# A change to a kernel

A Trainium2 kernel in raw Bass. Each change is traced through the code before it is run; then its result is given, and at the end why.

## The inputs

From the reference program:

~~~python
kernel_name = 'mk_decoder_preln_d2_seqx_r4_8694d9'
~~~

The reference program's inputs, by name, type and shape:

~~~text
x: float32 [8, 256, 256]
ctx_2048: float32 [8, 256, 512]
mask_BxS2_fk1: float32 [8, 256]
mask_BxS2_if0: int32 [8, 256]
L0_attn_Wq: float32 [256, 256]
L0_attn_Wk: float32 [256, 256]
L0_attn_Wv: float32 [256, 256]
L0_attn_Wo: float32 [256, 256]
L0_attn_bo: float32 [256]
L0_xattn_W_src: float32 [512, 512]
L0_xattn_b_src: float32 [512]
L0_xattn_W_tgt: float32 [256, 256]
L0_xattn_b_tgt: float32 [256]
L0_xattn_W_out: float32 [256, 512]
L0_xattn_b_out: float32 [256]
L0_ffn_w_router: float32 [256, 8]
L0_ffn_b_router: float32 [8]
L0_ffn_w1: float32 [8, 256, 1024]
L0_ffn_b1: float32 [8, 1024]
L0_ffn_w2: float32 [8, 1024, 256]
L0_ffn_b2: float32 [8, 256]
L1_attn_Wq: float32 [256, 256]
L1_attn_Wk: float32 [256, 256]
L1_attn_Wv: float32 [256, 256]
L1_attn_Wo: float32 [256, 256]
L1_xattn_W_in: float32 [256, 256]
L1_xattn_b_in: float32 [256]
L1_xattn_g_res: float32 [256]
L1_xattn_g_init: float32 [512]
L1_ffn_gate_w: float32 [8, 256]
L1_ffn_gate_b: float32 [8]
L1_ffn_expert_w: float32 [8, 256, 256]
L1_ffn_expert_b: float32 [8, 256]
~~~

## The kernel

This version passes the check below. Parts that the changes do not touch are left out, as marked.

~~~python
from contextlib import ExitStack
import concourse.bass as bass
from concourse import mybir
F32 = mybir.dt.float32
BF16 = mybir.dt.bfloat16
I32 = mybir.dt.int32
U32 = mybir.dt.uint32
ALU = mybir.AluOpType
ACT = mybir.ActivationFunctionType
X = mybir.AxisListType.X
P = 128
NB = 8
# ... lines 13 to 17 left out
CT = DC // P
# ... lines 19 to 24 left out
RH, RD = 16, 16
GH = 4
TOPK = 13
# ... lines 28 to 33 left out
        self.sem, self.per = sem, per
# ... lines 35 to 38 left out
    def __init__(self, sems, per, first=0):
        self.sems, self.per, self.first = sems, per, first
# ... lines 41 to 43 left out
class OwnSignal:
    def __init__(self, sem, per):
        self.sem, self.per = sem, per
    def __call__(self, b, j=None):
        return self.sem, b[1] * self.per + (self.per if j is None else j)
class OwnHalfSignal:
    def __init__(self, sems, per):
        self.sems, self.per = sems, per
    def __call__(self, b, j=None):
        return self.sems[b[1]], self.per if j is None else j
def finish(eng, own):
    for s in own:
        for sem, count in [(s.sem, 2 * s.per)] if isinstance(s, OwnSignal) else [(x, s.per) for x in s.sems]:
            eng.wait_ge(sem, count)
            eng.sem_clear(sem)
# ... lines 59 to 63 left out
        def sb(name, shape, dt=F32):
            return ctx.enter_context(nc.sbuf_tensor(name, shape, dt))
        def sem(name):
            return ctx.enter_context(nc.semaphore(name))
# ... lines 68 to 104 left out
def norm_stats(dve, x, stats, mv, var, got, b, scale_add=(1.0, LN_EPS)):
# ... lines 106 to 112 left out
    dve.tensor_scalar(var[h][:, :], mv[h][:, :, 1], *scale_add, ALU.mult, ALU.add).then_inc(got["var"].sem, 1)
def norm_apply(dve, x, xn, mv, rstd, got, b):
    h = b[1]
    dve.wait_ge(*got["rstd"](b))
    for t in range(TB):
        dve.tensor_scalar(xn[h][:, t, :], x(t), mv[h][:, t, 0:1], rstd[h][:, t:t + 1],
                          ALU.subtract, ALU.mult).then_inc(got["xn"].sem, 1)
# ... lines 120 to 126 left out
def layer0(nc, a, g, used):
    with ExitStack() as ctx:
        def sb(name, shape, dt=F32):
            return ctx.enter_context(nc.sbuf_tensor(name, shape, dt))
        def sb2(name, shape, dt=F32):
            return [sb(f"{name}{h}", shape, dt) for h in range(2)]
        def sem(name):
            used.append(ctx.enter_context(nc.semaphore(name)))
            return used[-1]
        def sig(name, per):
            return Signal(sem(name), per)
        def turns(name, per):
            return HalfSignal([sem(f"{name}{h}") for h in range(2)], per)
        dve_own, late_own, early_own = [], [], []
        idle_r, idle_nr, idle_sr = OwnSignal(sem("pool_idle"), 1), OwnSignal(sem("pool_idle_early"), 1), OwnSignal(sem("pool_idle_slots"), 1)
        def own(name, per):
            dve_own.append(OwnSignal(sem(name), per))
            return dve_own[-1]
        def late(name, per):
            late_own.append(OwnSignal(sem(name), per))
            return late_own[-1]
        def own_turns(name, per):
            dve_own.append(OwnHalfSignal([sem(f"{name}{h}") for h in range(2)], per))
            return dve_own[-1]
        def early(name, per):
            early_own.append(OwnSignal(sem(name), per))
# ... lines 153 to 172 left out
        before = sb("before", [P, P])
# ... lines 174 to 176 left out
        mhalf = sb("mhalf", [P, TB])
# ... lines 178 to 190 left out
        src = sb2("src", [P, CT, S])
# ... lines 192 to 235 left out
        sc_psum, smax_r, nmax_r = turns("scores_psum", 4), own_turns("smax_r", 4), turns("nmax_r", 4)
        pexp, pT_psum, pT_a, pT_v = turns("pexp", 4 * GH), turns("probsT_psum", 4), turns("probsT_act", 4), turns("probsT_dve", 4)
        den_r, pnorm = own_turns("den_r", 4), turns("probs_normed", 4)
# ... lines 239 to 282 left out
        def _(sp):
            def load_src(n, h):
                sp.dma_start(src[h][:, :, :], a["ctxT"][bass.ds(n * DC, DC), :].rearrange("(c p) s -> p c s", p=P)).then_inc(src_in.sems[h], 16)
# ... lines 286 to 307 left out
        def _(pool):
            pool.memset(zeros[:, :], 0.0).then_inc(s_zero, 1)
            pool.memset(mhalf[:, :], -0.5).then_inc(s_set, 1)
# ... lines 311 to 321 left out
            def power(N, b):
                pool.wait_ge(*N["var"](b))
                pool.tensor_tensor(rstd[b[1]][:, :], var[b[1]][:, :], mhalf[:, :], ALU.pow).then_inc(N["rstd"].sem, 1)
            def plus_lin_bias(b):
                x = x_all[:, bass.ds(tile_of(b), TB), :]
                pool.wait_ge(*N1["xn"](b))
                pool.tensor_tensor(idle[:, b[1]:b[1] + 1], mhalf[:, 0:1], mhalf[:, 0:1], ALU.add).then_inc(idle_nr.sem, 1)
                pool.tensor_tensor(x, x, lin_b[:, :].unsqueeze(1).broadcast_to([P, TB, D]), ALU.add).then_inc(xb1.sem, 1)
            def to_slots(b):
# ... lines 331 to 334 left out
                pool.tensor_tensor(idle[:, 4 + h:5 + h], mhalf[:, 0:1], mhalf[:, 0:1], ALU.add).then_inc(idle_sr.sem, 1)
# ... lines 336 to 341 left out
            def body(i, first_turn, last_turn):
# ... lines 343 to 345 left out
                if not first_turn:
                    for b in last:
                        to_slots(b)
                    finish(pool, [idle_sr])
                for b in B:
# ... lines 351 to 353 left out
                    for t in range(TB):
                        pool.tensor_tensor(xv[h][:, t, :], vb[h][:, t, :], mask_col[h][:, t:t + 1].broadcast_to([P, D]),
                                           ALU.mult).then_inc(xv_r.sem, 1)
                for b in B:
                    x = x_all[:, bass.ds(tile_of(b), TB), :]
                    pool.wait_ge(*N2["xn"](b))
                    pool.tensor_tensor(idle[:, 2 * 1 + b[1]:2 * 1 + b[1] + 1], mhalf[:, 0:1], mhalf[:, 0:1], ALU.add).then_inc(idle_r.sem, 1)
                    pool.tensor_tensor(x, x, out_b[:, :].unsqueeze(1).broadcast_to([P, TB, D]), ALU.add).then_inc(xb2.sem, 1)
# ... lines 362 to 366 left out
                if not last_turn:
                    for b in after:
                        plus_lin_bias(b)
                    finish(pool, [idle_nr])
                finish(pool, [idle_r])
# ... lines 372 to 375 left out
            finish(pool, [idle_nr])
# ... lines 377 to 386 left out
        def _(act):
# ... lines 388 to 393 left out
            def evac(out, psum, waits, done):
                for w in waits:
                    act.wait_ge(*w)
                act.activation(out, psum, ACT.Copy).then_inc(done, 1)
# ... lines 398 to 405 left out
            def body(i, first_turn):
# ... lines 407 to 417 left out
                for b in B:
# ... lines 419 to 423 left out
                    for t in range(TB):
                        act.activation(v_lin[h][:, t, :], bank[h][2 + t][:, D:2 * D], ACT.Copy).then_inc(vlin_r.sem, 1)
# ... lines 426 to 434 left out
                def exps(b, ch):
# ... lines 436 to 441 left out
                exps(*steps[0])
                for n, (b, ch) in enumerate(steps):
                    evac(probsT[b[1]][:, 0, :], bank[b[1]][0][:, :], [pT_psum(b, ch + 1)], pT_a.sems[b[1]])
                    if n + 1 < len(steps):
                        exps(*steps[n + 1])
# ... lines 447 to 451 left out
            act.activation(identb[:, :], identf[:, :], ACT.Copy).then_inc(s_cast, 1)
            act.activation(beforeb[:, :], before[:, :], ACT.Copy).then_inc(s_cast, 1)
# ... lines 454 to 462 left out
        def _(pe):
# ... lines 464 to 486 left out
            def source_keys(b, k, c):
                h = b[1]
                for q in range(CT):
                    last = pe.matmul(bank[h][k][:, c * S:(c + 1) * S], src_w[:, q, c * P:(c + 1) * P], src[h][:, q, :],
# ... lines 491 to 493 left out
            def source_values(b, t):
                h = b[1]
                for q in range(CT):
                    last = pe.matmul(bank[h][3][:, t * D:(t + 1) * D], src[h][:, q, t * P:(t + 1) * P], src_w[:, q, D:2 * D],
# ... lines 498 to 500 left out
            def body(i, first_turn, last_turn):
# ... lines 502 to 638 left out
                for n, (b, ch) in enumerate(steps):
# ... lines 640 to 674 left out
        def _(dve):
# ... lines 676 to 680 left out
            def logits(b):
                h = b[1]
                dve.wait_ge(*lg_psum(b))
                dve.tensor_tensor(logit[h][:, :, :], bank[h][0][:, 0:TB * NE].rearrange("p (t e) -> p t e", t=TB),
                                  router_b[:, :].unsqueeze(1).broadcast_to([P, TB, NE]), ALU.add).then_inc(lg_r.sem, 1)
            def choose(b):
# ... lines 687 to 693 left out
                dve.tensor_scalar(ntop[h][:, :], top[h][:, :, 0], -1.0, None, ALU.mult).then_inc(ntop_r.sem, 1)
# ... lines 695 to 702 left out
                dve.tensor_tensor(ohb[h][:, :, :], oneh[h][:, :, 0, :], oneh[h][:, :, 1, :], ALU.add).then_inc(ohb_r.sem, 1)
            def slots_taken(b):
                h = b[1]
                dve.wait_ge(*cnt_psum(b))
                dve.tensor_tensor(taken[h][:, :, :], bank[h][0][:, 0:TB * NE].rearrange("p (t e) -> p t e", t=TB),
                                  carry[:, :].unsqueeze(1).broadcast_to([P, TB, NE]), ALU.add).then_inc(taken_r.sem, 1)
                dve.wait_ge(*taken_r(b))
                dve.tensor_tensor(carry[:, :], carry[:, :], bank[h][0][:, 2 * NE:3 * NE], ALU.add).then_inc(carry_r.sem, 1)
                dve.wait_ge(*carry_r(b))
            def places(b):
                h = b[1]
                for t in range(TB):
                    dve.tensor_tensor(posm[h][:, t, :, :], oneh[h][:, t, :, :], taken[h][:, t, :].unsqueeze(1).broadcast_to([P, 2, NE]),
                                      ALU.mult).then_inc(posm_r.sem, 1)
                dve.wait_ge(*posm_r(b))
                dve.tensor_reduce(pos[h][:, :, :], posm[h][:, :, :, :], X, ALU.add).then_inc(pos_r.sem, 1)
                dve.wait_ge(*pos_r(b))
                dve.tensor_scalar(keep[h][:, :, :], pos[h][:, :, :], float(CAP), None, ALU.is_lt).then_inc(route_r.sem, 1)
                dve.tensor_scalar(over[h][:, :, :], pos[h][:, :, :], float(CAP), 4.0 * NE * CAP, ALU.is_ge, ALU.mult).then_inc(route_r.sem, 1)
                dve.tensor_scalar(posc[h][:, :, :], pos[h][:, :, :], float(CAP - 1), None, ALU.min).then_inc(route_r.sem, 1)
                dve.wait_ge(*route_r(b, 3))
                dve.scalar_tensor_tensor(rowf[h][:, :, :], topf[h][:, :, :], float(CAP), posc[h][:, :, :], ALU.mult, ALU.add).then_inc(route_r.sem, 1)
                dve.wait_ge(*route_r(b, 4))
                dve.tensor_tensor(slotf[h][:, :, :], rowf[h][:, :, :], over[h][:, :, :], ALU.add).then_inc(route_r.sem, 1)
# ... lines 727 to 731 left out
                dve.tensor_tensor(wk[h][:, :, :], tope[h][:, :, 0:2], keep[h][:, :, :], ALU.mult).then_inc(wgt_r.sem, 1)
                dve.wait_ge(*wgt_r(b, 2))
                dve.tensor_tensor(wk[h][:, :, :], wk[h][:, :, :], ws[h][:, :].unsqueeze(2).broadcast_to([P, TB, 2]), ALU.mult).then_inc(wgt_r.sem, 1)
                dve.wait_ge(*wgt_r(b, 3))
                dve.tensor_reduce(ws[h][:, :], wk[h][:, :, :], X, ALU.add).then_inc(wgt_r.sem, 1)
# ... lines 737 to 741 left out
                dve.tensor_tensor(g["choice_w"][:, bass.ds(tile_of(b), TB), :], wk[h][:, :, :],
                                  ws[h][:, :].unsqueeze(2).broadcast_to([P, TB, 2]), ALU.mult).then_inc(route_r.sem, 1)
            def keys_out(b, k):
                h = b[1]
                dve.wait_ge(*xk_psum(b))
                for c in range(DT):
                    dve.tensor_scalar(kraw[h][:, c, :], bank[h][k][:, c * S:(c + 1) * S], key_b[:, c:c + 1], None, ALU.add).then_inc(kraw_r.sem, 1)
            def masked_keys(b):
# ... lines 750 to 752 left out
                dve.tensor_tensor(xk[h][:, :, :], kraw[h][:, :, :], mask_row[h][:, :].unsqueeze(1).broadcast_to([P, DT, S]),
                                  ALU.mult).then_inc(xk_r.sem, DT)
            def values_out(b):
                h = b[1]
                dve.wait_ge(*xv_psum(b))
                dve.tensor_tensor(vb[h][:, :, :], bank[h][3][:, :].rearrange("p (t d) -> p t d", t=TB),
                                  val_b[:, :].unsqueeze(1).broadcast_to([P, TB, D]), ALU.add).then_inc(vb_r.sem, 1)
            def body(i, first_turn, last_turn):
# ... lines 761 to 771 left out
                for b in B:
# ... lines 773 to 779 left out
                    dve.tensor_scalar(qrec[h][:, :], qrec[h][:, :], 0.25 / D, None, ALU.mult).then_inc(rec_r.sem, 1)
# ... lines 781 to 783 left out
                for b in B:
                    h = b[1]
                    dve.wait_ge(*kvo_psum(b))
                    for d in range(DT):
                        dve.tensor_scalar(kvo[h][:, d, :], bank[h][3][:, d * D:(d + 1) * D], krec[h][:, d:d + 1], None,
                                          ALU.mult).then_inc(kvo_r.sem, 1)
# ... lines 790 to 792 left out
                for b in B:
                    h = b[1]
                    dve.wait_ge(*mask_in(b))
                    dve.tensor_scalar(mask_bias[h][:, :], mask_row[h][:, :], 0.0, NEG, ALU.is_equal, ALU.mult).then_inc(mb_r.sem, 1)
                for b in B:
# ... lines 798 to 801 left out
                    for t in range(TB):
                        dve.scalar_tensor_tensor(xt(b)(t), bank[h][1][:, t * D:(t + 1) * D], qrec[h][:, t:t + 1], xt(b)(t),
                                                 ALU.mult, ALU.add).then_inc(x1.sem, 1)
# ... lines 805 to 817 left out
                for b in B:
                    h = b[1]
                    dve.wait_ge(*xq_psum(b))
                    for c in range(DT):
                        dve.scalar_tensor_tensor(xq[h][:, c, :], bank[h][1][:, c * S:(c + 1) * S], tgt_b[:, c:c + 1], mask_row[h][:, :],
                                                 ALU.add, ALU.mult).then_inc(xq_r.sem, 1)
                if not first_turn:
                    values_out(B[1])
                def maxima(b, ch):
# ... lines 827 to 832 left out
                    dve.tensor_scalar(nmax[h][:, ch, :], smax[h][:, ch, :], -XD ** -0.5, None, ALU.mult).then_inc(nmax_r.sems[h], 1)
                def normed(b, ch):
# ... lines 835 to 838 left out
                    for j in range(GH):
                        last = dve.tensor_scalar(probs[h][:, j, :], probs[h][:, j, :], den[h][:, ch, j:j + 1], None, ALU.mult)
# ... lines 841 to 844 left out
                for n, (b, ch) in enumerate(steps):
# ... lines 846 to 859 left out
                if not last_turn:
# ... lines 861 to 864 left out
                    finish(dve, early_own)
                def after_sources(b):
# ... lines 867 to 870 left out
                    dve.tensor_tensor(x, bank[h][1][:, :].rearrange("p (t d) -> p t d", t=TB), x, ALU.add).then_inc(x2.sem, TB)
# ... lines 872 to 880 left out
                finish(dve, dve_own)
                if not first_turn:
                    finish(dve, late_own)
# ... lines 884 to 887 left out
            finish(dve, early_own)
# ... lines 889 to 897 left out
def experts(nc, a, g, used):
    with ExitStack() as ctx:
        def sb(name, shape, dt=F32):
            return ctx.enter_context(nc.sbuf_tensor(name, shape, dt))
        def sb2(name, shape, dt=F32):
            return [sb(f"{name}{h}", shape, dt) for h in range(2)]
        def sem(name):
            used.append(ctx.enter_context(nc.semaphore(name)))
            return used[-1]
        def sig(name, per):
            return Signal(sem(name), per)
        def turns(name, per):
            return HalfSignal([sem(f"{name}{h}") for h in range(2)], per)
# ... lines 911 to 918 left out
        g_init, mhalf = sb("g_init", [P, D]), sb("mhalf_m", [P, TB])
# ... lines 920 to 934 left out
        h_psum, h_r = turns("hidden_psum", FT), turns("hidden_r", FT)
# ... lines 936 to 981 left out
        def _(pool):
            pool.memset(mhalf[:, :], -0.5).then_inc(s_set, 1)
# ... lines 984 to 992 left out
            def power(b):
                pool.wait_ge(*ms_r(b))
                pool.tensor_tensor(rrms[b[1]][:, :], msq[b[1]][:, :], mhalf[:, :], ALU.pow).then_inc(rr_r.sem, 1)
# ... lines 996 to 1007 left out
        def _(act):
# ... lines 1009 to 1013 left out
            act.activation(uptob[:, :, :], upto[:, :, :], ACT.Copy).then_inc(s_cast, 1)
            with act.Fori(0, PAIRS) as i:
# ... lines 1016 to 1026 left out
                for b in B:
                    act.wait_ge(*st_psum(b))
                    act.activation(state[b[1]][:, :, :].rearrange("p t d -> p (t d)"), bank[b[1]][3][:, :], ACT.Copy).then_inc(st_r.sem, 1)
        @block.tensor
        def _(pe):
            with pe.Fori(0, PAIRS) as i:
                B = [(i, 0), (i, 1)]
                for b in B:
                    h = b[1]
                    pe.wait_ge(*rows_in(b))
                    for c in range(DT):
                        for t, (s0, n) in enumerate(SLOTS):
# ... lines 1039 to 1074 left out
                for b in B:
                    h = b[1]
                    for t, (s0, n) in enumerate(SLOTS):
# ... lines 1078 to 1095 left out
        def _(dve):
            dve.wait_ge(g["s_l1"], g["n_l1"])
            with dve.Fori(0, PAIRS) as i:
# ... lines 1099 to 1106 left out
                for b in B:
# ... lines 1108 to 1111 left out
                    dve.tensor_tensor_scan(ends[h][:, :], lensf[h][:, :], zero[:, :], -1.0, ALU.add, ALU.add).then_inc(ends_r.sem, 1)
                    dve.wait_ge(*ends_r(b, 2))
                    dve.tensor_scalar(wrap[h][:, :], ends[h][:, :], 0.0, float(S), ALU.is_lt, ALU.mult).then_inc(ends_r.sem, 1)
                    dve.wait_ge(*ends_r(b, 3))
                    dve.tensor_tensor(ends[h][:, :], ends[h][:, :], wrap[h][:, :], ALU.add).then_inc(ends_r.sem, 1)
# ... lines 1117 to 1122 left out
                    for t in range(TB):
                        dve.tensor_scalar(edge[h][:, t, :], ones[:, :], hits[h][:, t:t + 1], None, ALU.mult).then_inc(edge_r.sem, 1)
                for b in B:
                    h = b[1]
                    dve.wait_ge(*sq_r(b))
                    dve.tensor_scalar(msq[h][:, :], ssum[h][:, :], 1.0 / DC, 1e-5, ALU.mult, ALU.add).then_inc(ms_r.sem, 1)
                for b in B:
                    h = b[1]
                    dve.wait_ge(*cs_psum(b))
                    dve.tensor_scalar(plug[h][:, :], bank[h][3][:, 0:S], -1.0, 0.0, ALU.add, ALU.max).then_inc(plug_r.sem, 1)
# ... lines 1133 to 1135 left out
                for b in B:
                    h = b[1]
                    dve.wait_ge(*rr_r(b))
                    for t in range(TB):
                        dve.scalar_tensor_tensor(u[h][:, t, :], patch[h][:, t, 0:D], rrms[h][:, t:t + 1], g_init[:, :],
                                                 ALU.mult, ALU.mult).then_inc(u_r.sem, 1)
                for b in B:
                    h = b[1]
                    dve.wait_ge(*out_sent(b, 0))
                    for t, (s0, n) in enumerate(SLOTS):
                        dve.wait_ge(*o_psum(b, t + 1))
                        dve.tensor_tensor(outr[h][0:n, t, :], bank[h][t][0:n, 0:D], b2[h][0:n, :], ALU.add).then_inc(o_r.sem, 1)
                for b in B:
                    h = b[1]
                    dve.wait_ge(*dp_psum(b))
                    dve.tensor_tensor(g["depool_all"][:, bass.ds(tile_of(b), TB), :], bank[h][3][:, :].rearrange("p (t d) -> p t d", t=TB),
                                      g["b_in"][:, :].unsqueeze(1).broadcast_to([P, TB, D]), ALU.add).then_inc(dp_done.sems[h], 1)
def layer1(nc, a, g, used):
    with ExitStack() as ctx:
        def sb(name, shape, dt=F32):
            return ctx.enter_context(nc.sbuf_tensor(name, shape, dt))
        def sb2(name, shape, dt=F32):
            return [sb(f"{name}{h}", shape, dt) for h in range(2)]
        def sem(name):
            used.append(ctx.enter_context(nc.semaphore(name)))
            return used[-1]
        def sig(name, per):
            return Signal(sem(name), per)
        def turns(name, per):
            return HalfSignal([sem(f"{name}{h}") for h in range(2)], per)
        dve_own, early_own = [], []
        idle_r, idle_gr = OwnSignal(sem("pool_idle_b"), 1), OwnSignal(sem("pool_idle_gather"), 1)
        def own(name, per):
            dve_own.append(OwnSignal(sem(name), per))
            return dve_own[-1]
        def own_turns(name, per):
            dve_own.append(OwnHalfSignal([sem(f"{name}{h}") for h in range(2)], per))
            return dve_own[-1]
        def early(name, per):
            early_own.append(OwnSignal(sem(name), per))
            return early_own[-1]
        def norm_signals(name, own=own):
            return {"stats": own(name + "_stats", TB), "mv": own(name + "_mv", TB), "var": sig(name + "_var", 1),
                    "rstd": sig(name + "_rstd", 1), "xn": sig(name + "_xn", TB), "xt": sig(name + "_xt_psum", 1),
                    "xts": sig(name + "_xt", DT)}
        bank, x_all, identf, identb = g["bank"], g["x_all"], g["identf"], g["identb"]
        NG = RH // GH
        NT = 2 * GH
        W1, W0 = GH * S, GH * P
        SPAN = [(k * S, S) if k < GH else (W1 + (k - GH) * P, P) for k in range(NT)]
        causal, causalb = sb("causal", [P, P]), sb("causalb", [P, P], BF16)
        mhalf = sb("mhalf_b", [P, TB])
        rows_i, wts = sb2("rows_i", [P, TB * 2], U32), sb2("wts", [P, TB, 2])
        got = sb2("got", [P, TB * 2, D])
        stats, mv = sb2("stats_b", [P, TB, 6]), sb2("mv_b", [P, TB, 2])
        var, rstd = sb2("var_b", [P, TB]), sb2("rstd_b", [P, TB])
        xn, xnT = sb2("xn_b", [P, TB, D]), sb2("xnT_b", [P, DT * S])
        qk, turned = sb2("qk", [P, TB, 512]), sb2("turned", [P, TB, 512])
        shared = sb2("shared", [P, 2 * (W1 + W0)])
        roped = [shared[h][:, 0:TB * 2 * RH * 32].rearrange("p (t a c) -> p t a c", t=TB, a=2 * RH) for h in range(2)]
        vals = sb2("vals", [P, TB, RH, 32])
        qkT = sb2("qkT", [P, NG, 2, S])
        top1, top2 = sb2("top1", [P, NT, 8]), sb2("top2", [P, NT, 8])
        nmax = sb2("nmax_b", [P, NT])
        rest, keptT = [x[:, 0:W1 + W0] for x in shared], [x[:, W1 + W0:2 * (W1 + W0)] for x in shared]
        exps, kept = sb2("exps", [P, W1 + W0]), sb2("kept", [P, W1 + W0])
# ... lines 1202 to 1207 stand in the diff
        gl, gtop, ngt = sb2("gl", [P, NE]), sb2("gtop", [P, 8]), sb2("ngt", [P, 1])
        ge, gates, gsum = sb2("ge", [P, NE]), sb2("gates", [P, NE]), sb2("gsum", [P, 1])
        NH = 3
        hid = [[sb(f"hid_b{h}{k}", [P, 512])[:, :] for k in range(NH - 1)] + [turned[h][:, 1, :]] for h in range(2)]
        acc, y = [turned[h][:, 0, :] for h in range(2)], sb2("y", [P, TB, D])
        idle_vr = own("dve_idle", NG)
        s_half, s_zero, s_set, s_const, s_cast = sem("minus_half_set"), sem("pads_zeroed"), sem("b_memsets_done"), sem("causal_loaded"), sem("causal_cast")
        idx_r, wts_r = sig("rows_i_r", 1), early("wts_r", 1)
        got_in = g["got_in"]
        comb = early("combined", 2 * TB)
        N4, N5, N6 = norm_signals("n4", early), norm_signals("n5"), norm_signals("n6")
        qk_psum, v_psum, qk_r, v_r = sig("qk_psum", TB), sig("v_psum", 1), sig("qk_r", TB), sig("v_r", TB)
        rope_a, rope_r = own("rope_parts", TB * 3), sig("roped_r", TB)
        qkT_psum, qkT_r = sig("qkT_psum", NG), sig("qkT_r", NG)
        sc_psum = turns("scores_b_psum", NG)
# ... lines 1223 to 1230 stand in the diff
        aT_psum, aT_r, ao_psum, x4 = sig("attT_psum", 1), sig("attT_r", 1), sig("att_out_psum", 1), own("x4_ready", 1)
        xd, win_psum, x5 = sig("x_plus_depool", 1), sig("win_psum", 1), own("x5_ready", 1)
        pb_r, gl_psum, gl_r = sig("pooled_bcast", DT), sig("gate_psum", 1), own("gl_r", 1)
        gtop_r, ngt_r, ge_r, gm_r = own("gtop_r", 1), sig("ngt_r", 1), sig("gate_exp", 1), own("gates_r", 4)
        e_psum, e_r, acc_r = turns("expert_psum", NE), turns("expert_gelu", NE), turns("acc_r", NE)
        f_psum, y_r = sig("final_psum", 1), HalfSignal([sem(f"y_r{h}") for h in range(2)], 1, 1)
        y_out = HalfSignal([sem(f"y_stored{h}") for h in range(2)], 16, 1)
        EXPERTS = [(0, 0), (1, 0), (2, 0)] + [x for e in range(3, NE) for x in ((e - 3, 1), (e, 0))] + [(e, 1) for e in range(NE - 3, NE)]
        block = ctx.enter_context(nc.Block())
        @block.sync
        def _(sp):
            sp.dma_start(causal[:, :], a["c_causal"]).then_inc(s_const, 16)
            for h in range(2):
                sp.sem_inc(y_out.sems[h], y_out.first)
                sp.sem_inc(y_r.sems[h], y_r.first)
            with sp.Fori(0, PAIRS) as i:
                for b in [(i, 0), (i, 1)]:
                    h = b[1]
                    sp.wait_ge(*y_r(b))
                    sp.dma_start(a["out"][bass.ds((i * 2 + h) * S, S), :].rearrange("(t p) d -> p t d", p=P), y[h][:, :, :]).then_inc(y_out.sems[h], 16)
            for h in range(2):
                sp.wait_ge(*y_out((PAIRS - 1, h)))
        @block.gpsimd
        def _(pool):
            pool.memset(mhalf[:, :], -0.5).then_inc(s_half, 1)
            pool.wait_ge(s_half, 1)
            def gather(b):
                h = b[1]
                pool.wait_ge(*idx_r(b))
                pool.tensor_tensor(idle[:, h:h + 1], mhalf[:, 0:1], mhalf[:, 0:1], ALU.add).then_inc(idle_gr.sem, 1)
                for k in range(2 * TB):
                    pool.indirect_dma_start(
                        out=got[h][:, k, :], out_offset=None, in_=g["expert_rows"],
                        in_offset=bass.IndirectOffsetOnAxis(ap=rows_i[h][:, k:k + 1], axis=0),
                        bounds_check=NE * CAP - 1, oob_is_err=False).then_inc(got_in.sems[h], 16)
            for h in range(2):
                gather((0, h))
            pool.memset(ones[:, :], 1.0).then_inc(s_set, 1)
            for h in range(2):
                pool.memset(shared[h][:, :], 0.0).then_inc(s_set, 1)
                pool.memset(vals[h][:, :, :, RD:32], 0.0).then_inc(s_zero, 1)
            pool.wait_ge(s_zero, 2)
            for h in range(2):
                pool.memset(vals[h][:, :, :, RD], 1.0).then_inc(s_set, 1)
            pool.wait_ge(s_set, 5)
            def power(v, out, waits, done, b):
                pool.wait_ge(*waits)
                pool.tensor_tensor(out[b[1]][:, :], v[b[1]][:, :], mhalf[:, :], ALU.pow).then_inc(done, 1)
            def body(i, last_turn):
                B, after = [(i, 0), (i, 1)], [(i + 1, 0), (i + 1, 1)]
# ... lines 1281 to 1286 stand in the diff
                    pool.wait_ge(*N5["xn"](b))
                    pool.tensor_tensor(idle[:, 2 + b[1]:3 + b[1]], mhalf[:, 0:1], mhalf[:, 0:1], ALU.add).then_inc(idle_r.sem, 1)
# ... lines 1289 to 1295 stand in the diff
                    finish(pool, [idle_gr])
            for h in range(2):
                power(var, rstd, N4["var"]((0, h)), N4["rstd"].sem, (0, h))
            finish(pool, [idle_gr])
            with pool.Fori(0, PAIRS - 1) as i:
                body(i, False)
            body(PAIRS - 1, True)
        @block.scalar
        def _(act):
            act.wait_ge(s_const, 16)
            act.activation(causalb[:, :], causal[:, :], ACT.Copy).then_inc(s_cast, 1)
            act.wait_ge(s_set, 5)
            def copy(out, psum, done, *waits, **kw):
                for w in waits:
                    act.wait_ge(*w)
                act.activation(out, psum, ACT.Copy, **kw).then_inc(done, 1)
            def body(i):
                B = [(i, 0), (i, 1)]
                for b in B:
                    h = b[1]
                    act.wait_ge(*N4["xt"](b))
                    for c in range(DT):
                        copy(xnT[h][:, c * S:(c + 1) * S], bank[h][0][:, c * S:(c + 1) * S], N4["xts"].sem)
                for b in B:
                    h = b[1]
                    for t in range(TB):
                        copy(qk[h][:, t, :], bank[h][2 + t][:, :], qk_r.sem, qk_psum(b, t + 1))
                for b in B:
                    h = b[1]
                    for q in range(NG):
                        copy(qkT[h][:, q, :, :].rearrange("p a c -> p (a c)"), bank[h][q][:, :], qkT_r.sem, qkT_psum(b, q + 1))
                def turned_out(b, gr):
                    copy(outT[b[1]], bank[b[1]][3][:, 0:S], oT_r.sems[b[1]], oT_psum(b, gr + 1))
                def heads_out(b, gr):
                    h = b[1]
                    copy(att[h][:, :, gr:RH:NG, :], bank[h][3][:, S:2 * S].rearrange("p (t a c) -> p t a c", t=TB, a=GH)[:, :, :, 0:RD + 1],
                         av_r.sems[h], av_psum(b, gr + 1))
                steps = [(b, gr) for gr in range(NG) for b in B]
                for n_step, (b, gr) in enumerate(steps):
# ... lines 1335 to 1345 stand in the diff
                        act.wait_ge(*v_psum(b))
                        for t in range(TB):
                            copy(vals[h][:, t, :, 0:RD], bank[h][3][:, t * D:(t + 1) * D].rearrange("p (a c) -> p a c", c=RD), v_r.sem)
                    if n_step >= 2:
                        turned_out(*steps[n_step - 2])
                        heads_out(*steps[n_step - 2])
                    if n_step == len(steps) - 1:
                        turned_out(*steps[-2])
                        heads_out(*steps[-2])
                    for q in range(3):
                        copy(keptT[h][:, q * 512:(q + 1) * 512], bank[h][q][:, :], kT_r.sems[h], kT_psum(b, 3 * gr + q + 1))
                turned_out(*steps[-1])
                copy(attT[B[0][1]][:, :], bank[B[0][1]][0][:, :], aT_r.sem, aT_psum(B[0]))
                heads_out(*steps[-1])
                copy(attT[B[1][1]][:, :], bank[B[1][1]][0][:, :], aT_r.sem, aT_psum(B[1]))
                for b in B:
                    h = b[1]
                    act.wait_ge(*N5["xt"](b))
                    for c in range(DT):
                        copy(xnT[h][:, c * S:(c + 1) * S], bank[h][2][:, c * S:(c + 1) * S], N5["xts"].sem, scale=g["g_res"][:, c:c + 1])
                for b in B:
                    h = b[1]
                    act.wait_ge(*N6["xt"](b))
                    for c in range(DT):
                        copy(xnT[h][:, c * S:(c + 1) * S], bank[h][0][:, c * S:(c + 1) * S], N6["xts"].sem, accum_out=pooled[h][:, c:c + 1])
                for e, h in EXPERTS:
                    b = B[h]
                    if e == 0:
                        act.wait_ge(*ngt_r(b))
                        act.activation(ge[h][:, :], gl[h][:, :], ACT.Exp, bias=ngt[h][:, 0:1]).then_inc(ge_r.sem, 1)
# ... lines 1376 to 1386 left out
        def _(pe):
# ... lines 1388 to 1392 left out
            def body(i, last_turn):
                B, after = [(i, 0), (i, 1)], [(i + 1, 0), (i + 1, 1)]
                def scores(b, gr):
                    h = b[1]
                    r0 = 32 * gr
                    if gr == 0:
                        pe.wait_ge(*qkT_r(b))
                    else:
                        pe.wait_ge(*kT_r(b, 3 * gr))
                    for k, (o, n) in enumerate(SPAN):
# ... lines 1403 to 1416 left out
                for b in B:
                    h = b[1]
                    pe.wait_ge(*rope_r(b))
                    for gr in range(NG):
                        for q in range(2):
                            for t in range(TB):
                                last = pe.transpose(bank[h][gr][:, q * S + t * P:q * S + (t + 1) * P],
                                                    roped[h][:, t, q * RH + gr * GH:q * RH + (gr + 1) * GH, :].rearrange("p a c -> p (a c)"),
                                                    identf[:, :])
                        last.then_inc(qkT_psum.sem, 1)
                    scores(b, 0)
                    for t in range(TB):
                        for k in range(DT):
                            last = pe.matmul(bank[h][3][:, t * D:(t + 1) * D], xnT[h][:, k * S + t * P:k * S + (t + 1) * P],
                                             g["qkv_w"][:, k, 512:768], start=(k == 0), stop=(k == DT - 1))
                    last.then_inc(v_psum.sem, 1)
                def weighted(b, gr):
                    h = b[1]
                    pe.wait_ge(*kT_r(b, 3 * gr + 3))
                    if gr == 0:
                        pe.wait_ge(*v_r(b))
                    else:
                        pe.wait_ge(*av_r(b, gr))
                    for s in range(TB):
                        for j in range(GH):
                            last = pe.matmul(bank[h][3][32 * j:32 * j + 32, s * P:S], vals[h][:, s, j * NG + gr, :],
                                             keptT[h][:, (3 * j + 2 * s) * P:(3 * j + 2 + s) * P], start=(s == 0), stop=(s == TB - 1))
                    last.then_inc(oT_psum.sems[h], 1)
                def heads_back(b, gr):
                    h = b[1]
                    pe.wait_ge(*oT_r(b, gr + 1))
                    for t in range(TB):
                        last = pe.transpose(bank[h][3][:, S + t * P:S + (t + 1) * P], outT[h][:, t * P:(t + 1) * P], identf[:, :])
                    last.then_inc(av_psum.sems[h], 1)
                steps = [(b, gr) for gr in range(NG) for b in B]
                for n_step, (b, gr) in enumerate(steps):
                    h = b[1]
                    if n_step == len(steps) - 1:
                        weighted(*steps[-2])
# ... lines 1456 to 1462 stand in the diff
                            last.then_inc(kT_psum.sems[h], 1)
                    if 1 <= n_step < len(steps) - 1:
                        weighted(*steps[n_step - 1])
                    if gr < NG - 1:
                        scores(b, gr + 1)
                    if 1 <= n_step < len(steps) - 1:
                        heads_back(*steps[n_step - 1])
                def turn_heads(b):
                    pe.wait_ge(*attn_r(b))
                    transpose_rows(pe, bank[b[1]][0], attn[b[1]], identf).then_inc(aT_psum.sem, 1)
                def out_projection(b):
                    h = b[1]
                    pe.wait_ge(*aT_r(b))
                    for t in range(TB):
                        for k in range(DT):
                            last = pe.matmul(bank[h][1][:, t * D:(t + 1) * D], attT[h][:, k * S + t * P:k * S + (t + 1) * P],
                                             g["attn_out_w"][:, k, :], start=(k == 0), stop=(k == DT - 1))
                    last.then_inc(ao_psum.sem, 1)
                def turn_normed(N, b, k):
                    pe.wait_ge(*N["xn"](b))
                    transpose_rows(pe, bank[b[1]][k], xn[b[1]], identf).then_inc(N["xt"].sem, 1)
                def in_projection(b):
                    h = b[1]
                    pe.wait_ge(*N5["xts"](b))
                    for t in range(TB):
                        for k in range(DT):
                            last = pe.matmul(bank[h][1][:, t * D:(t + 1) * D], xnT[h][:, k * S + t * P:k * S + (t + 1) * P],
                                             g["win_w"][:, k, :], start=(k == 0), stop=(k == DT - 1))
                    last.then_inc(win_psum.sem, 1)
                def expert(b, e):
# ... lines 1493 to 1546 left out
        def _(dve):
# ... lines 1548 to 1553 left out
            def combine(b):
# ... lines 1555 to 1557 left out
                for k in range(2):
                    for t in range(TB):
                        if k:
                            dve.wait_ge(*comb(b, t + 1))
                        dve.scalar_tensor_tensor(xt(b)(t), got[h][:, 2 * t + k, :], wts[h][:, t, k:k + 1], xt(b)(t),
                                                 ALU.mult, ALU.add).then_inc(comb.sem, 1)
# ... lines 1564 to 1566 left out
            def body(i, last_turn):
                B, after = [(i, 0), (i, 1)], [(i + 1, 0), (i + 1, 1)]
                for b in B:
                    h = b[1]
                    for t in range(TB):
                        q2 = qk[h][:, t, :].rearrange("p (a two) -> p a two", two=2)
                        o2 = turned[h][:, t, :].rearrange("p (a two) -> p a two", two=2)
                        s2 = g["rope_sin"][:, t, :].rearrange("p (a two) -> p a two", two=2)
                        heads = roped[h][:, t, :, 0:RD]
                        dve.wait_ge(*qk_r(b, t + 1))
                        for e in range(2):
                            dve.tensor_tensor(o2[:, :, e], q2[:, :, 1 - e], s2[:, :, e], ALU.mult).then_inc(rope_a.sem, 1)
                        dve.tensor_tensor(heads, qk[h][:, t, :].rearrange("p (a c) -> p a c", c=RD),
                                          g["rope_cos"][:, t, :].rearrange("p (a c) -> p a c", c=RD), ALU.mult).then_inc(rope_a.sem, 1)
                        dve.wait_ge(*rope_a(b, 3 * t + 3))
                        dve.tensor_tensor(heads, heads, turned[h][:, t, :].rearrange("p (a c) -> p a c", c=RD), ALU.add).then_inc(rope_r.sem, 1)
                if not last_turn:
                    for b in after:
                        choices(b)
                for gr in range(NG):
                    for b in B:
                        h = b[1]
                        dve.wait_ge(*sc_psum(b, gr + 1))
                        dve.memset(idle_v[:, 2 * gr + h:2 * gr + h + 1], 0.0).then_inc(idle_vr.sem, 1)
                        for k, (o, n) in enumerate(SPAN):
                            dve.max(top1[h][:, k, :], bank[h][o // 512][:, o % 512:o % 512 + n]).then_inc(top1_r.sems[h], 1)
                        for k, (o, n) in enumerate(SPAN):
                            dve.wait_ge(*top1_r(b, NT * gr + k + 1))
                            dve.match_replace(rest[h][:, o:o + n], top1[h][:, k, :], bank[h][o // 512][:, o % 512:o % 512 + n], -3.0e38).then_inc(rest_r.sems[h], 1)
                            if k == 0:
                                dve.wait_ge(*top1_r(b, NT * (gr + 1)))
                                dve.tensor_scalar(nmax[h][:, :], top1[h][:, :, 0], -RD ** -0.5, None, ALU.mult).then_inc(nmax_r.sems[h], 1)
                        for k, (o, n) in enumerate(SPAN):
                            dve.wait_ge(*rest_r(b, NT * gr + k + 1))
                            dve.max(top2[h][:, k, :], rest[h][:, o:o + n]).then_inc(top2_r.sems[h], 1)
# ... lines 1602 to 1608 stand in the diff
                    h = b[1]
                    dve.wait_ge(*av_r(b))
                    dve.reciprocal(attr[h][:, :, :], att[h][:, :, :, RD]).then_inc(den_r.sem, 1)
                    dve.wait_ge(*den_r(b))
                    dve.tensor_tensor(attn[h][:, :, :].rearrange("p t (a c) -> p t a c", c=RD), att[h][:, :, :, 0:RD],
                                      attr[h][:, :, :].unsqueeze(3).broadcast_to([P, TB, RH, RD]), ALU.mult).then_inc(attn_r.sem, 1)
                def after_attention(b):
                    h = b[1]
                    x = x_all[:, bass.ds(tile_of(b), TB), :]
                    dve.wait_ge(*ao_psum(b))
                    dve.tensor_tensor(x, bank[h][1][:, :].rearrange("p (t d) -> p t d", t=TB), x, ALU.add).then_inc(x4.sem, 1)
                    dve.wait_ge(*x4(b))
                    norm_stats(dve, xt(b), stats, mv, var, N5, b, (1.0 + RMS_EPS, RMS_EPS * LN_EPS))
                def after_patches(b):
                    h = b[1]
                    x = x_all[:, bass.ds(tile_of(b), TB), :]
                    dve.wait_ge(*win_psum(b))
                    dve.wait_ge(*xd(b))
                    dve.tensor_tensor(x, bank[h][1][:, :].rearrange("p (t d) -> p t d", t=TB), x, ALU.add).then_inc(x5.sem, 1)
                    dve.wait_ge(*x5(b))
                    norm_stats(dve, xt(b), stats, mv, var, N6, b)
                def pooled_rows(b):
                    h = b[1]
                    dve.wait_ge(*N6["xts"](b))
                    for c in range(DT):
                        dve.tensor_scalar(pooledb[h][:, c, :], ones[:, :], pooled[h][:, c:c + 1], 1.0 / S, ALU.mult, ALU.mult).then_inc(pb_r.sem, 1)
                def gate(b):
                    h = b[1]
                    dve.wait_ge(*gl_psum(b))
                    dve.tensor_tensor(gl[h][:, :], bank[h][3][:, 0:NE], g["gate_b"][:, :], ALU.add).then_inc(gl_r.sem, 1)
# ... lines 1639 to 1641 left out
                    dve.tensor_scalar(ngt[h][:, :], gtop[h][:, 0:1], -1.0, None, ALU.mult).then_inc(ngt_r.sem, 1)
                    dve.wait_ge(*ge_r(b))
                    dve.scalar_tensor_tensor(gates[h][:, :], gl[h][:, :], gtop[h][:, 1:2], ge[h][:, :], ALU.is_ge, ALU.mult).then_inc(gm_r.sem, 1)
                    dve.wait_ge(*gm_r(b, 1))
                    dve.tensor_reduce(gsum[h][:, :], gates[h][:, :], X, ALU.add).then_inc(gm_r.sem, 1)
# ... lines 1647 to 1649 left out
                    dve.tensor_scalar(gates[h][:, :], gates[h][:, :], gsum[h][:, 0:1], None, ALU.mult).then_inc(gm_r.sem, 1)
                def output(b):
# ... lines 1652 to 1654 left out
                    dve.tensor_tensor(y[h][:, :, :], bank[h][3][:, :].rearrange("p (t d) -> p t d", t=TB), x_all[:, bass.ds(tile_of(b), TB), :],
                                      ALU.add).then_inc(y_r.sems[h], 1)
# ... lines 1657 to 1669 left out
                for n, (e, h) in enumerate(EXPERTS):
# ... lines 1671 to 1674 left out
                    if e == 0:
                        dve.wait_ge(*gm_r(b))
                        dve.tensor_scalar(acc[h][:, :], hid[h][0][:, :], gates[h][:, 0:1], None, ALU.mult).then_inc(acc_r.sems[h], 1)
                    else:
                        dve.wait_ge(*acc_r(b, e))
                        dve.scalar_tensor_tensor(acc[h][:, :], hid[h][e % NH][:, :], gates[h][:, e:e + 1], acc[h][:, :], ALU.mult, ALU.add).then_inc(acc_r.sems[h], 1)
# ... lines 1681 to 1689 left out
                finish(dve, dve_own)
                if not last_turn:
                    finish(dve, early_own)
# ... lines 1693 to 1701 left out
            finish(dve, early_own)
# ... lines 1703 to 1781 left out
~~~

## The check

Each version is built for the chip and then run in the instruction-level simulator with its race detector on. The run must end, and the outputs must be finite and agree with the reference within bounds. A version can fail by a data race, a semaphore race, a deadlock, NaN or inf, wrong values, a read of memory that it has not written, or a refusal by the build. The simulator fills memory that was never written with NaN and refuses most reads of bytes that still belong to an earlier tile. The race detector takes semaphore waits and drains, with what follows from them, as order. Queue order serves between TensorE's matmuls and transposes, except in the row-tile case below; on another engine it does not order a compute instruction's write after an earlier compute instruction's read, whatever the distance. It also counts as data races, when nothing orders them, two engines on one PSUM bank and 32-partition quadrant, reads included; two matmuls from different row tiles of one tiling mode into one bank and quadrant; and two Pool instructions in which different Q7 cores both read or both write the same 16 partitions, the cores being counted from each operand's start partition. A wait on an engine's compute instruction covers its earlier compute instructions. Most reads of SBUF or PSUM bytes last written under another tensor's name are refused, padding included.

## Change 1, to the kernel above

~~~diff
--- before.py
+++ after.py
@@ -1202,6 +1202,7 @@
         att, attr, attn = sb2("att", [P, TB, RH, RD + 1]), sb2("attr", [P, TB, RH]), xn
         attT = sb2("attT", [P, DT * S])
         outT = [attT[h][:, 0:S] for h in range(2)]
+        idle_m = sb("idle_m", [P, 2 * NG])
         idle, idle_v = sb("idle", [P, 4]), sb("idle_v", [P, 2 * NG])
         pooled, pooledb = sb2("pooled", [P, DT]), sb2("pooledb", [P, DT, P])
         ones = sb("ones_b", [P, P])
@@ -1223,8 +1224,13 @@
         top1_r, nmax_r = own_turns("top1_r", NG * NT), turns("nmax_b_r", NG)
         rest_r, top2_r = own_turns("rest_r", NG * NT), own_turns("top2_r", NG * NT)
         exp_r = turns("exps_r", NG)
-        kept_r = turns("kept_r", NG * NT)
-        KEEP, KEPT_FOR = (0, 4, 1, 5, 2, 3, 6, 7), (4, 7, 8)
+        POOL_KEEP = (3, 7)
+        NK, NP = NT - len(POOL_KEEP), len(POOL_KEEP)
+        idle_mr = OwnSignal(sem("pool_idle_mask"), NG)
+        mask_r = OwnHalfSignal([sem(f"pool_mask_r{h}") for h in range(2)], NG * NP)
+        kept_r, pool_kept_r = turns("kept_r", NG * NK), turns("pool_kept_r", NG * NP)
+        copied = [{k: qk[h][:, n, 0:SPAN[k][1]] for n, k in enumerate(POOL_KEEP)} for h in range(2)]
+        KEEP, KEPT_FOR = (0, 4, 1, 5, 2, 6), (4, 6, 6)
         kT_psum, kT_r = turns("keptT_psum", NG * 3), turns("keptT_r", NG * 3)
         oT_psum, oT_r, av_psum, av_r = turns("outT_psum", NG), turns("outT_r", NG), turns("att_psum", NG), turns("att_r", NG)
         den_r, attn_r = own("att_recip", 1), sig("attn_r", 1)
@@ -1281,6 +1287,17 @@
                 if not last_turn:
                     for b in after:
                         gather(b)
+                for gr in range(NG):
+                    for b in B:
+                        h = b[1]
+                        pool.wait_ge(*kept_r(b, NK * gr + 1))
+                        pool.tensor_tensor(idle_m[:, 2 * gr + h:2 * gr + h + 1], mhalf[:, 0:1], mhalf[:, 0:1], ALU.add).then_inc(idle_mr.sem, 1)
+                        for k in POOL_KEEP:
+                            pool.tensor_scalar(copied[h][k], copied[h][k], top2[h][:, k, TOPK - 9:TOPK - 8], None, ALU.is_ge).then_inc(mask_r.sems[h], 1)
+                        for n_mask, k in enumerate(POOL_KEEP):
+                            o, n = SPAN[k]
+                            pool.wait_ge(*mask_r(b, NP * gr + n_mask + 1))
+                            pool.tensor_tensor(kept[h][:, o:o + n], copied[h][k], exps[h][:, o:o + n], ALU.mult).then_inc(pool_kept_r.sems[h], 1)
                 for b in B:
                     power(var, rstd, N5["var"](b), N5["rstd"].sem, b)
                     x = x_all[:, bass.ds(tile_of(b), TB), :]
@@ -1289,7 +1306,7 @@
                     pool.tensor_tensor(x, x, g["depool_all"][:, bass.ds(tile_of(b), TB), :], ALU.add).then_inc(xd.sem, 1)
                 for b in B:
                     power(var, rstd, N6["var"](b), N6["rstd"].sem, b)
-                finish(pool, [idle_r])
+                finish(pool, [idle_r, idle_mr, mask_r])
                 if not last_turn:
                     for b in after:
                         power(var, rstd, N4["var"](b), N4["rstd"].sem, b)
@@ -1335,11 +1352,14 @@
                     h = b[1]
                     act.wait_ge(*nmax_r(b, gr + 1))
                     if gr > 0:
-                        act.wait_ge(*kept_r(b, NT * gr))
+                        act.wait_ge(*kept_r(b, NK * gr))
+                        act.wait_ge(*pool_kept_r(b, NP * gr))
                     for k, (o, n) in enumerate(SPAN):
                         if o % 512 == 0:
                             act.wait_ge(*rest_r(b, NT * gr + (o + 512) // n - (0 if k < GH else W1 // n - GH)))
                         src = bank[h][o // 512][:, o % 512:o % 512 + n]
+                        if k in POOL_KEEP:
+                            act.activation(copied[h][k], src, ACT.Copy)
                         last = act.activation(exps[h][:, o:o + n], src, ACT.Exp, bias=nmax[h][:, k:k + 1], scale=RD ** -0.5)
                     last.then_inc(exp_r.sems[h], 1)
                     if n_step < 2:
@@ -1456,7 +1476,9 @@
                         heads_back(*steps[-2])
                     for q in range(3 * GH):
                         if q % 4 == 0:
-                            pe.wait_ge(*kept_r(b, NT * gr + KEPT_FOR[q // 4]))
+                            pe.wait_ge(*kept_r(b, NK * gr + KEPT_FOR[q // 4]))
+                        if q == 8:
+                            pe.wait_ge(*pool_kept_r(b, NP * (gr + 1)))
                         j, o = q // 3, (W1 + q // 3 * P, q // 3 * S, q // 3 * S + P)[q % 3]
                         last = pe.transpose(bank[h][q // 4][:, (q % 4) * P:(q % 4 + 1) * P], kept[h][:, o:o + P], identf[:, :])
                         if q % 4 == 3:
@@ -1602,7 +1624,8 @@
                         dve.wait_ge(*exp_r(b, gr + 1))
                         for k in KEEP:
                             o, n = SPAN[k]
-                            dve.wait_ge(*top2_r(b, NT * gr + k + 1))
+                            if k == KEEP[0]:
+                                dve.wait_ge(*top2_r(b, NT * (gr + 1)))
                             dve.scalar_tensor_tensor(kept[h][:, o:o + n], bank[h][o // 512][:, o % 512:o % 512 + n], top2[h][:, k, TOPK - 9:TOPK - 8],
                                                      exps[h][:, o:o + n], ALU.is_ge, ALU.mult).then_inc(kept_r.sems[h], 1)
                 def attention_rows(b):
~~~

### Trace

**Step 1, the hunks.**
- H1: new SBUF tensor `idle_m` [P, 8] fp32, 32 bytes per partition.
- H2: `POOL_KEEP = (3, 7)`, NK = 6, NP = 2. New semaphores: `idle_mr` (1), `mask_r` (2), `pool_kept_r` (2). `copied` is a set of views into `qk`. `KEEP` and `KEPT_FOR` are changed.
- H3: a Pool loop over 4 groups × 2 halves. It masks `copied` in place, then writes `kept` spans 3 and 7.
- H4: `finish` on Pool also takes `idle_mr` and `mask_r`.
- H5: ACT's waits are changed, and ACT copies spans 3 and 7 from PSUM into `copied`.
- H6: PE's waits before the kept transposes are changed.
- H7: DVE waits for all of `top2_r` once, before its first kept span.

**Step 2, shapes.** The two [P, 128] halves per S give S = 256. With GH = 4, W1 = 1024 and W0 = 512, so SPAN 0..3 = (0, 256), (256, 256), (512, 256), (768, 256) and SPAN 4..7 = (1024, 128) to (1408, 128). Spans 0, 1 lie in bank 0, spans 2, 3 in bank 1, and spans 4..7 in bank 2. `copied[h][3]` is `qk[h][:, 0, 0:256]` and `copied[h][7]` is `qk[h][:, 1, 0:128]`; both fit the 512-wide rows and are disjoint. `qk` is fp32, so the ACT Copy of fp32 PSUM keeps the values that `is_ge` compares. The product mask × exps is what the former fused instruction computed.

**Step 3, Pool operands.** All operands of the new Pool instructions are SBUF: `copied`, `top2`, `exps`, `kept`, `idle_m`, `mhalf`. The Trainium skill's PSUM page forbids GpSimd any PSUM operand, and the ACT copy is what avoids one. The threshold `top2[h][:, k, 4:5]` is a [P, 1] fp32 pointer scalar. Every operand starts at partition 0 over 128 partitions, so each Q7 core keeps to its own 16. The Trainium skill does not list `is_ge` for Pool's `tensor_scalar`; nothing shown forbids it. The call has the argument form that DVE uses.

**Step 4, does Pool read written data?** Pool waits `kept_r(b, NK * gr + 1)`. For gr = 0 of the first pair that is 1, incremented by DVE's kept instruction for span 0. DVE issued it after `dve.wait_ge(*exp_r(b, gr + 1))` and after `top2_r(b, NT * (gr + 1))`, which is 8. The `exp_r` increment sits on ACT's last exp, span 7, and a wait on it covers the earlier ACT instructions, including both unsignalled copies. So `copied`, `exps` and `top2` are all complete. At gr = 2 the waits are 13 and 24; at gr = 3, 19 and 32. All three inputs are closed by that one wait. Between the mask and the multiply, Pool waits `mask_r` at 2·gr + 1 and 2·gr + 2, so its own read after write is closed too.

**Step 5, ACT overwriting `qk`.** Could the first copy at gr = 0 destroy rows that rope still reads? ACT first does `act.wait_ge(*nmax_r(b, gr + 1))`, and nmax is on DVE after every rope instruction of both halves. A wait on it covers them. For gr > 0, ACT waits `pool_kept_r(b, NP * gr)`: 2, 4, 6. Those follow Pool's reads of `copied` and `exps` for the previous group; `kept_r(b, NK * gr)` at 6, 12, 18 covers DVE's reads. At the next pair, ACT writes `qk` again in `copy(qk[h][:, t, :], ...)`. Before that, its own stream waited `kT_psum(b, 3 * gr + q + 1)` up to 12, and PE had waited `pool_kept_r` at 8. The overwrite is ordered.

**Step 6, `top2` and `kept` reuse.** DVE rewrites `top2[h]` at gr + 1 after `sc_psum(b, gr + 2)`. PE issues those scores after this step's transposes, hence after `pool_kept_r(b, NP * (gr + 1))`, so Pool has finished with the old thresholds. Pool's next write of `kept` follows the next group's first DVE kept instruction, hence the same scores, and `scores` waits `kT_r(b, 3 * gr)`, after all of PE's reads. DVE and Pool write disjoint columns of `kept`. The next pair's gr = 0 has the same chain through PE order.

**Step 7, the transposes.** Per q, the offsets are:
- q 0..3: spans 4, 0, 0, 5. `KEEP` = (0, 4, 1, 5, 2, 6), so count 4 covers them and all DVE reads of bank 0.
- q 4..7: spans 1, 1, 6, 2. Count 6 covers them, and bank 1's last DVE kept read (span 2).
- q 8..11: spans 2, 7, 3, 3. Count 6 plus `pool_kept_r` at 2(gr + 1).

May PE write bank 1 while ACT copies span 3 from it? ACT's copy precedes `exp_r`, which DVE awaited before any kept instruction. Bank 2 holds for the same reason.

**Step 8, ACT against DVE in PSUM.** The span 3 copy comes after the wait at k = 2: (512 + 512) // 256 = 4 rest instructions. The span 7 copy comes after the wait at k = 4: (1024 + 512) // 128 − 4 = 8. DVE's `match_replace` on those banks is then done, and its next PSUM reads follow `exp_r`. No bank is shared at one time.

**Step 9, counts and clears.** `idle_mr` gets 4 × 2 = 8 increments per body, and `finish` waits 2 × 4 = 8. Each `mask_r` semaphore gets 4 × 2 = 8, and `finish` waits per = 8. Only Pool waits on or clears these, after its last use. `pool_kept_r` comes from `turns` and is never cleared in the body, as with `kept_r`; each half gains 8 per pair, equal to its per. The body of `HalfSignal` is left out; its printed uses fit a running count.

**Step 10, can it stall?** Pool first runs `gather(after)`, which waits `idx_r`; the printed DVE order puts `choices(after)` before the group loop, and that function's body is left out. Then Pool follows (gr, b) in the order DVE uses. DVE's kept instructions wait only on ACT and DVE. ACT at (b, gr) waits Pool for gr − 1, PE at (b, gr) waits Pool for gr, and Pool waits one DVE increment. N5 power and `xd` are needed only after the attention loop. No cycle appears.

**Step 11, remaining places.** `idle_m` is written and never read. The space growth is 32 bytes, and the total cannot be formed. Five semaphores are added in a layer whose printed declarations number about a hundred, against the 256 on the core, of which some are reserved.

**Step 12, weighing.** No fault was found in the printed lines. The riskiest access is Pool's read of ACT's unsignalled copies in `qk`, closed by `pool.wait_ge(*kept_r(b, NK * gr + 1))` through `dve.wait_ge(*exp_r(b, gr + 1))`; the reuse is closed by `act.wait_ge(*pool_kept_r(b, NP * gr))`. The remaining doubt is the build's view of Pool's `tensor_scalar` comparison and the lines left out. The version is expected to pass.

Verdict before the run: it passes the check (chance of passing: 86 in 100).

### Result

The version passed the check.

## Why change 1 passed

A near version was refused by the build:

~~~text
AssertionError: tensor_tensor on nc.gpsimd: is_ge with in0 dt.float32, in1 dt.float32 and out dt.float32 has no Pool-engine datapath: with a floating-point out the Pool engine runs only pow, or add, subtract and mult on floating-point inputs (neuron-cc: NCC_IBIR766 "the Pool engine only supports pow/add/subtract/mult for float TensorTensor", or NCC_IXCG966 / NCC_IXCG083 when in0 is a 32- or 64-bit integer); use nc.vector.tensor_tensor
  line 95, in decoder: layer1(nc, a, g, [])
  line 1257, in layer1: @block.gpsimd
  line 1317, in _: body(i, False)
[cut]
~~~

From that version to this one (the hunks that bear on the fault; 4 others are left out):

~~~diff
--- before.py
+++ after.py
@@ -1289,9 +1291,8 @@
                     for b in B:
                         h = b[1]
-                        pool.wait_ge(*exp_r(b, gr + 1))
+                        pool.wait_ge(*kept_r(b, NK * gr + 1))
+                        pool.tensor_tensor(idle_m[:, 2 * gr + h:2 * gr + h + 1], mhalf[:, 0:1], mhalf[:, 0:1], ALU.add).then_inc(idle_mr.sem, 1)
                         for k in POOL_KEEP:
-                            o, n = SPAN[k]
-                            pool.wait_ge(*top2_r(b, NT * gr + k + 1))
-                            pool.tensor_tensor(copied[h][k], copied[h][k], top2[h][:, k, TOPK - 9:TOPK - 8].broadcast_to([P, n]), ALU.is_ge).then_inc(mask_r.sems[h], 1)
+                            pool.tensor_scalar(copied[h][k], copied[h][k], top2[h][:, k, TOPK - 9:TOPK - 8], None, ALU.is_ge).then_inc(mask_r.sems[h], 1)
                         for n_mask, k in enumerate(POOL_KEEP):
                             o, n = SPAN[k]
~~~

The change could most easily break on what Pool may execute. The near version masked with `pool.tensor_tensor(copied[h][k], copied[h][k], top2[h][:, k, TOPK - 9:TOPK - 8].broadcast_to([P, n]), ALU.is_ge)`, and its message refused `is_ge` with float inputs and output. The rule comes from that message: a Pool `tensor_tensor` with a floating-point out runs only pow, or add, subtract and mult on floating-point inputs.

This version uses `pool.tensor_scalar(copied[h][k], copied[h][k], top2[h][:, k, TOPK - 9:TOPK - 8], None, ALU.is_ge)`, with the threshold as a per-partition scalar. The build took it. The other Pool `tensor_tensor` calls added use ADD and MULT, both on the permitted list.

The new reads hold by printed waits. `pool.wait_ge(*kept_r(b, NK * gr + 1))` follows DVE's wait for `exp_r(b, gr + 1)` and `top2_r(b, NT * (gr + 1))`, so the unsignalled ACT copies, the exps and all eight thresholds are ready. `pool_kept_r` then holds back ACT's next copies and PE's transposes from q = 8.

The near version also waited directly on `exp_r` and `top2_r`, and lacked the `idle_m` instruction. It stopped at the build, so whether those lines mattered is not run.

On a chip. No chip run of this version is shown, and a pass in the simulator leaves that open.

The trace in hindsight. Steps 4 to 8 decided the ordering; their recounted values agree: waits 13 and 24 at gr = 2, 19 and 32 at gr = 3, rest counts 4 and 8, and span orders 4, 0, 0, 5 / 1, 1, 6, 2 / 2, 7, 3, 3. Step 3 let `is_ge` on Pool stand with "nothing shown forbids it", an absence of a rule that step 12 kept as a remaining doubt, and never tested the multiply's op; the build's acceptance settles both doubts. Step 9 rests on the left-out body of `HalfSignal`, step 10 on the left-out body of `choices`, and step 11's "about a hundred" semaphores is an estimate. The pass settles these for the simulator only.

To carry over. When an elementwise comparison moves to Pool, check the instruction form together with its op and dtypes: here `is_ge` on floats was refused as `tensor_tensor` and accepted as `tensor_scalar` with a per-partition scalar.
